# A change to a kernel

A Trainium2 kernel in Tile. Each change is traced through the code before it is run; then its result is given, and at the end why.

## The kernel

This version passes the check below. Parts that the changes do not touch are left out, as marked.

~~~python
import math
from contextlib import ExitStack
from itertools import chain
import numpy as _np
import concourse.bass as bass
import concourse.tile as tile
from concourse import mybir
from concourse._compat import with_exitstack
from concourse.masks import make_identity
F32 = mybir.dt.float32
F32R = mybir.dt.float32r
AF = mybir.ActivationFunctionType
# ... lines 13 to 16 left out
P = 128
SH = 256
H = 512
class K:
# ... lines 21 to 24 left out
    def hi(self, eng, dst, src):
        nc = self.nc
        if eng == "a":
            nc.scalar.copy(dst, src)
        elif eng == "v":
            nc.vector.tensor_copy(dst, src)
        else:
            nc.gpsimd.tensor_scalar(dst, src, 1.0, 1.0, ALU.mult, ALU.mult)
    def lo(self, eng, dst, src, hi):
        nc = self.nc
        e = nc.vector if eng == "v" else nc.gpsimd
        e.tensor_tensor(dst, src, hi.bitcast(F32), ALU.subtract)
    def split(self, hi, lo, src, e1="a", e2="v"):
        self.hi(e1, hi, src)
        self.lo(e2, lo, src, hi)
# ... lines 40 to 45 left out
def layer0(k, B, ident, xn, xT, cT, wq, wk, wv, woT, alpha, zout):
    tc, nc = k.tc, k.nc
    scale = 1.0 / math.sqrt(H)
    with ExitStack() as ctx:
        wp = ctx.enter_context(tc.tile_pool(name="l0w", bufs=1, reuse_waits="tile"))
# ... lines 51 to 55 left out
        with tc.tile_pool(name="l0s", bufs=2, reuse_waits="tile") as sp:
            for (a, b, dh, dl) in ((wk, wq, MTh, MTl), (wv, woT, WVh, WVl)):
                hl = []
                for nm, src in (("a", a), ("b", b)):
                    f = sp.tile([P, 4, H], F32, tag="wf", name="wf")
                    nc.sync.dma_start(f, src.rearrange("(c p) h -> p c h", p=P))
                    h_ = sp.tile([P, 4, H], F32R, tag="wh" + nm, name="wh")
                    l_ = sp.tile([P, 4, H], F32R, tag="wl" + nm, name="wl")
# ... lines 64 to 71 left out
        ip = ctx.enter_context(tc.tile_pool(name="l0i", bufs=2, reuse_waits="tile"))
        sp = ctx.enter_context(tc.tile_pool(name="l0t", bufs=2, reuse_waits="tile"))
        s2 = ctx.enter_context(tc.tile_pool(name="l0sm", bufs=3, reuse_waits="tile"))
        pp = ctx.enter_context(tc.tile_pool(name="l0p", bufs=2, space=PSUM, reuse_waits="tile"))
        for bp in range(B // 2):
            b0 = 2 * bp
            xc = {}
            for nm, src in (("c", cT), ("x", xT)):
# ... lines 80 to 82 left out
                h_ = ip.tile([P, 4, 2, SH], F32R, tag=nm + "h", name="inh")
                l_ = ip.tile([P, 4, 2, SH], F32R, tag=nm + "l", name="inl")
# ... lines 85 to 94 left out
            for bb in range(2):
                b = b0 + bb
                uh = sp.tile([P, 2, H], F32R, name="uh"); ul = sp.tile([P, 2, H], F32R, name="ul")
                for st in range(2):
                    ps = gp.tile([P, H], F32, tag="g", name="g")
                    sl = slice(st * P, st * P + P)
                    k.mm3(ps, [(ch[:, c, bb, sl], cl[:, c, bb, sl], WVh[:, c], WVl[:, c]) for c in range(4)])
                    k.split(uh[:, st], ul[:, st], ps)
                S = pp.tile([P, 2, SH], F32, tag="S", name="S")
                for it in range(2):
                    sl = slice(it * P, it * P + P)
# ... lines 106 to 108 left out
                nb = s2.tile([P, 2], F32, name="nb")
                nc.vector.tensor_scalar(nb, mx, -scale, None, ALU.mult)
                sm = s2.tile([P, 2], F32, name="sm")
# ... lines 112 to 118 left out
                T = pp.tile([P, 2, SH], F32, tag="T", name="T")
# ... lines 120 to 124 left out
                xr = s2.tile([P, 2, H], F32, name="xr")
                nc.sync.dma_start(xr, xn[b].rearrange("(t p) h -> p t h", p=P))
                z = s2.tile([P, 2, H], F32, name="z")
                for it in range(2):
                    ps = gp.tile([P, H], F32, tag="g", name="g")
                    sl = slice(it * P, it * P + P)
# ... lines 131 to 133 left out
def layer1(k, B, ident, z, u, w, woT, bo, rwb, zout):
    tc, nc = k.tc, k.nc
    NP = 8
    NU = (B // 2) * NP
    ET = mybir.EngineType
    with ExitStack() as ctx:
        E = ctx.enter_context
# ... lines 141 to 146 left out
        with tc.tile_pool(name="l1zz", bufs=1, reuse_waits="tile") as zzp:
            zz = zzp.tile([64, 512], F32, name="zz")
            nc.vector.memset(zz, 0.0)
            for i in range(2):
                for bb in range(2):
                    for h in range(2):
                        r = 64 + 2 * bb + h
                        nc.scalar.copy(X2s[i][64:128, bb, h], zz)
                        nc.vector.tensor_scalar(K2s[i][64:128, bb, h], ident[64:128, r:r + 1].broadcast_to((64, 512)), -1.0, None, ALU.mult)
        xp = pool(name="l1x", bufs=2)
# ... lines 157 to 160 left out
        bot = op.tile([P, 2], F32, name="bot", bufs=1); nc.sync.dma_start(bot, bo)
# ... lines 162 to 166 left out
        sm = pool(name="l1s", bufs=2)
# ... lines 168 to 172 left out
        U, A, posts = {}, {}, []
# ... lines 174 to 178 left out
        def acts(bp, q):
            d = A[bp]
            f, c = d["f", q], q % 2
            h_ = zp.tile([P, 2, 512], F32R, tag=f"{q}h", name="zh")
            l_ = zp.tile([P, 2, 512], F32R, tag=f"{q}l", name="zl")
            k.split(h_, l_, f, "a", "v" if q % 2 or bp == 0 else "p")
            d[q] = h_, l_
            if q == 0:
                d["acc"] = ap_.tile([P, 2, 2, 512], F32, tag="acc", name="acc")
            if q < 2:
                nc.scalar.activation(d["acc"][:, c], f, AF.Identity, bias=bot[:, c:c + 1])
# ... lines 190 to 192 left out
        def weights(un, t, eng="pp"):
# ... lines 194 to 196 left out
            for i in range(2):
                k.split(wh[:, i], wl[:, i], wf[:, i], *eng)
            U[un]["w", t] = wh, wl
        def gemm(un, t, i, part):
# ... lines 201 to 214 left out
            if i == 0:
                if t == 0:
                    d["X1"], d["X2"] = xp.tile([P, 2, 2, 512], F32R, tag="X1", name="X1"), X2s[un % 2]
                elif t == 1:
                    d["K1"], d["K2"] = xp.tile([P, 2, 2, 512], F32R, tag="K1", name="K1"), K2s[un % 2]
                else:
                    d["VT"] = vp.tile([P, 2, 512], F32, tag="VT", name="VT", bufs=1)
            bias = lambda h: rb[h * 64:h * 64 + 64, un % NP:un % NP + 1]
            def act():
                if t == 2:
                    nc.scalar.copy(d["VT"][:, :, hs], ps)
                for h in range(2 if t < 2 else 0):
                    src = ps[h * 64:h * 64 + 64]
                    if t == 0:
                        nc.scalar.activation(d["X1"][0:64, :, h, hs], src, AF.Identity, bias=bias(h))
                    else:
                        nc.scalar.copy(d["K1"][0:64, :, h, hs], src)
            def rest():
                for h in range(2):
                    src = ps[h * 64:h * 64 + 64]
                    if t == 0:
                        nc.vector.scalar_tensor_tensor(d["X1"][64:128, :, h, hs], src, bias(h), d["X1"][0:64, :, h, hs].bitcast(F32), ALU.add, ALU.subtract)
                    else:
                        nc.vector.tensor_tensor(d["K2"][0:64, :, h, hs], src, d["K1"][0:64, :, h, hs].bitcast(F32), ALU.subtract)
                if i == 1:
                    a_, b_ = (d["X2"][0:64], d["X1"][0:64]) if t == 0 else (d["K1"][64:128], d["K1"][0:64])
                    for bb in range(2):
                        k.hi("p", a_[:, bb], b_[:, bb].bitcast(F32))
            posts.append((act, rest if t < 2 else None))
        def turn_v(un, bb):
# ... lines 245 to 248 left out
            v = d["V", bb] = vp.tile([P, 4, P], F32, tag="V", name="V")
            posts.append((lambda: nc.scalar.copy(v, ps), None))
        def row_max(un, m):
            d = U[un]
            bb, h, it = m // 2 % 2, m % 2, m // 4
            if m == 0:
                d["mc"] = sm.tile([P, 4, 4], F32, name="mc")
            ps = p_s.tile([P, 512], F32, tag="s", name="s")
            nc.tensor.matmul(ps, d["X1"][:, bb, h, it * P:it * P + P], d["K1"][:, bb, h], start=True, stop=True)
            nc.vector.tensor_reduce(d["mc"][:, it, 2 * bb + h:2 * bb + h + 1], ps, AX.X, ALU.max)
        def max_rows(un):
            d = U[un]
            pm = p_s.tile([4, 512], F32, tag="s", name="pm")
            for it in range(4):
                nc.tensor.transpose(pm[:, it * P:it * P + P], d["mc"][:, it], ident)
            for bb in range(2):
                for h in range(2):
                    nc.scalar.copy(d["X2"][64:68, bb, h], pm)
        def probs(un, s):
# ... lines 268 to 271 left out
                d["P", s // 2] = ppl.tile([P, 2, 512], F32, tag="P", name="Pt")
# ... lines 273 to 275 left out
            ins = nc.scalar.activation(d["P", s // 2][:, h], ps, AF.Exp, scale=0.125)
            if un == NU - 1 and s >= 12:
                k.mark["a" if s < 15 else "a2"] = getattr(ins, "ins", ins)
        def pv(un, g):
            d = U[un]
            bb, j = divmod(g, 4)
            if j == 0:
                d["pav"] = p_a.tile([P, 512], F32, tag="av", name="pav")
            pav, Pt = d["pav"], d["P", g]
            for h in range(2):
                nc.tensor.matmul(pav[h * 64:h * 64 + 64], d["V", bb][:, j, h * 64:h * 64 + 64], Pt[:, h], start=(j == 0), stop=(j == 3))
            if j == 1:
                d["Q", bb] = ppl.tile([P, 2, 512], F32, tag="Q", name="Q", bufs=2)
                ins = nc.vector.tensor_tensor(d["Q", bb], d["P", g - 1], Pt, ALU.add)
                if un == NU - 1 and bb == 1:
                    k.mark["v"] = getattr(ins, "ins", ins)
            elif j > 1:
                nc.vector.tensor_tensor(d["Q", bb], d["Q", bb], Pt, ALU.add)
            if j == 3:
                av = d["av", bb] = ap_.tile([P, 512], F32, tag="av", name="av", bufs=3)
                posts.append((lambda: nc.scalar.copy(av, pav), None))
# ... lines 297 to 299 left out
        def wo_split(un):
            wo = U[un]["wo"] = [op.tile([P, SH], F32R, tag=n, name=n) for n in ("woh", "wol")]
            k.split(*wo, U[un]["wof"], "p", "p")
        def sums(un):
# ... lines 304 to 307 left out
            def spread():
                ss = ap_.tile([P, 512], F32, tag="av", name="ss", bufs=3)
                nc.scalar.copy(ss, ps)
# ... lines 311 to 313 left out
                rr = sm.tile([P, 16], F32, tag="rr", name="rr")
                nc.sync.dma_start(rr, d1.rearrange("r (q c) -> (r q) c", c=16))
                d["rr"] = rr
            posts.append((spread, None))
        def sums2(un):
            d = U[un]
            r2 = sm.tile([P, 16], F32, tag="r2", name="r2")
# ... lines 321 to 327 left out
        def sums_now(un, bb):
# ... lines 329 to 333 left out
            r = sm.tile([P, 8], F32, tag="r2", name="r2")
            nc.vector.reciprocal(r, ps)
            D = ppl.tile([P, 2, 512], F32, tag="P", name="D")
            for h in range(2):
                for it in range(4):
                    nc.vector.tensor_scalar(D[:, h, it * P:it * P + P], ident, r[:, 4 * h + it:4 * h + it + 1], None, ALU.mult)
# ... lines 340 to 346 left out
        def heads(un, bb, eng="ap"):
            d = U[un]
            an = d["av", bb]
            nc.vector.tensor_tensor(an, an, d["r", bb], ALU.mult)
            d["a", bb] = [ap_.tile([P, 512], F32R, tag=n, name=n, bufs=1) for n in ("ah", "al")]
            k.split(*d["a", bb], an, *eng)
        def outproj(un, bb, ot):
# ... lines 354 to 358 left out
            posts.append((lambda: nc.vector.tensor_tensor(acc[:, ot, bb], acc[:, ot, bb], po, ALU.add), None))
        def centre(bp, bb):
# ... lines 361 to 366 left out
            def post():
                for ot in range(2):
                    x = acc[:, ot, bb]
                    ins = nc.vector.tensor_tensor(x, x, ps, ALU.subtract)
# ... lines 371 to 373 left out
            posts.append((None, post))
        def variance(bp, bb):
# ... lines 376 to 380 left out
            if bb == 0:
                d["va"] = sm.tile([P, 8], F32, tag="va", name="va", bufs=1)
            posts.append((None, lambda: nc.vector.tensor_copy(d["va"][:, 4 * bb:4 * bb + 4], ps)))
        def deviation(bp):
            va = A[bp]["va"]
            nc.scalar.activation(va, va, AF.Sqrt, bias=k.eps)
            nc.vector.reciprocal(va, va)
        def spread_dev(bp, bb):
            d = A[bp]
            D = d["D", bb] = ppl.tile([P, 2, 4, P], F32, tag="P", name="D")[:, 0]
            for it in range(4):
                nc.vector.tensor_scalar(D[:, it], ident, d["va"][:, 4 * bb + it:4 * bb + it + 1], None, ALU.mult)
        def normed(bp, bb):
# ... lines 394 to 396 left out
            def post():
                for ot in range(2):
                    x = d["acc"][:, ot, bb]
                    nc.vector.tensor_tensor(x, x, ps.rearrange("p q c -> p (q c)"), ALU.mult)
                nc.sync.dma_start(zout[2 * bp + bb].rearrange("(t p) l -> p t l", p=P), d["acc"][:, :, bb])
            posts.append((None, post))
# ... lines 403 to 416 left out
        for un in range(-1, NU + 1):
# ... lines 418 to 421 left out
            for s in range(16):
                todo, posts = posts, []
                for f, _ in todo:
                    if f:
                        f()
                if s < 7:
                    for _, f in todo:
                        if f:
                            f()
                if prv and s == 0:
                    pv(un - 1, 7)
                    posts.pop()[0]()
# ... lines 434 to 452 left out
                if cur and s >= 2 and s % 2 == 0:
                    pv(un, s // 2 - 1)
                if s >= 7:
                    for _, f in todo:
                        if f:
                            f()
                if prv and not end:
                    if s == 1:
                        sums(un - 1)
# ... lines 462 to 528 left out
def ln_rows(k, pool, dst, src, n):
    nc = k.nc
    mv = pool.tile([P, n, 2], F32, tag="mv", name="mv")
    for i in range(n):
        st = pool.tile([P, 6], F32, tag="st", name="st")
        nc.vector.bn_stats(st, src[i])
        nc.vector.bn_aggr(mv[:, i], st)
    sd = pool.tile([P, n], F32, tag="sd", name="sd")
    nc.scalar.activation(sd, mv[:, :, 1], AF.Sqrt, bias=k.eps)
    rd = pool.tile([P, n], F32, tag="rd", name="rd")
    nc.vector.reciprocal(rd, sd)
    for i in range(n):
        nc.vector.tensor_scalar(dst[i], src[i], mv[:, i, 0:1], rd[:, i:i + 1], ALU.subtract, ALU.mult)
def attention(k, B, ident, xin, xout, wq, wk, wv, wo, bq, bk, bv, bo, lns, lnb, mask, kvT):
    tc, nc = k.tc, k.nc
    HD = 32
    scale = 1.0 / math.sqrt(HD)
    self_kv = kvT is None
    NB = B // 2
    with ExitStack() as ctx:
        E = ctx.enter_context
        sp = E(tc.tile_pool(name="atp", bufs=4, reuse_waits="tile"))
        ip = E(tc.tile_pool(name="ati", bufs=1, reuse_waits="tile"))
        sm = E(tc.tile_pool(name="atm", bufs=4, reuse_waits="tile"))
        cp = E(tc.tile_pool(name="atc", bufs=1, reuse_waits="tile"))
        hl = E(tc.tile_pool(name="ath", bufs=1, reuse_waits="tile"))
        cp2 = E(tc.tile_pool(name="atd", bufs=1, reuse_waits="tile"))
        qp = E(tc.tile_pool(name="atq", bufs=2, reuse_waits="tile"))
        xp = E(tc.tile_pool(name="atx", bufs=2, reuse_waits="tile"))
        pg = E(tc.tile_pool(name="atg", bufs=2, space=PSUM, reuse_waits="tile"))
        p_s = E(tc.tile_pool(name="ats", bufs=2, space=PSUM, reuse_waits="tile"))
        p_a = E(tc.tile_pool(name="ata", bufs=1, space=PSUM, reuse_waits="tile"))
        S, masks = {}, {}
        def load_in(bp):
            d = S[bp] = {}
# ... lines 564 to 579 stand in the diff
            nc.sync.dma_start(t, a.broadcast_to((P, H)))
            return t
        def col(nm, a):
            t = cp2.tile([P, 4], F32, name=nm)
            nc.sync.dma_start(t, a)
            return t
        s_, b_ = row("lns", lns), row("lnb", lnb)
        def pre(eng, ins):
            if eng in k.mark:
                tc.add_manual_dep(k.mark[eng], getattr(ins, "ins", ins).name, mybir.DependencyInfo(mybir.DependencyClass.NoSync, mybir.DependencyReason.DATA))
        def weight(name, src):
            h_, l_ = [(cp2 if name == "wv" else cp).tile([P, 4, H], F32R, name=name + e) for e in "hl"]
            s3 = src.rearrange("(c p) n -> p c n", p=P)
            for c0 in (0, 2):
                f = sp.tile([P, 2, H], F32, tag="T", name="wst")
                nc.sync.dma_start(f, s3[:, c0:c0 + 2])
                for c in (c0, c0 + 1):
                    ins = nc.scalar.copy(h_[:, c], f[:, c - c0])
                    if name != "wv":
                        pre("a", ins)
                    k.lo("v" if name == "wv" else "p", l_[:, c], f[:, c - c0], h_[:, c])
            return h_, l_
        W = {}
        def stats(bp, tks):
            d = S[bp]
            if "mv" not in d:
                d["mv"] = sm.tile([P, 4, 2], F32, tag="mv", name="mv", bufs=2)
            for tk in tks:
                st = sm.tile([P, 6], F32, tag="st", name="st")
                for ins in (nc.vector.bn_stats(st, d["xi"][:, tk]), nc.vector.bn_aggr(d["mv"][:, tk], st)):
                    if bp == 0:
                        pre("v", ins)
            if 3 in tks:
                d["sd"] = sm.tile([P, 4], F32, tag="sd", name="sd", bufs=2)
                ins = nc.scalar.activation(d["sd"], d["mv"][:, :, 1], AF.Sqrt, bias=k.eps)
                if bp == 0:
                    pre("a2", ins)
        def norm(bp, tks):
            d = S[bp]
            if 0 in tks:
                d["rd"] = sm.tile([P, 4], F32, tag="rd", name="rd", bufs=2)
                nc.vector.reciprocal(d["rd"], d["sd"])
            rd = d["rd"]
            for tk in tks:
                x = d["xi"][:, tk]
                ins = nc.vector.tensor_scalar(x, x, d["mv"][:, tk, 0:1], rd[:, tk:tk + 1], ALU.subtract, ALU.mult)
                if bp == 0:
                    pre("v2", ins)
                nc.gpsimd.tensor_tensor(x, x, s_, ALU.mult)
                nc.gpsimd.tensor_tensor(x, x, b_, ALU.add)
        def turn(bp, tk):
            d = S[bp]
            if tk == 0:
                d["x"] = [hl.tile([P, 4, 512], F32R, tag=n, name=n) for n in ("xh", "xl")]
                if self_kv:
                    d["kv"] = d["x"]
            ps = pg.tile([P, 4, P], F32, tag="g", name="g")
            for c in range(4):
# ... lines 638 to 651 stand in the diff
            os_ = slice(t * P, t * P + P)
            ps = pg.tile([P, 2, SH], F32, tag="g", name="g")
            k.mm3(ps, [(W[nm][0][:, c, os_], W[nm][1][:, c, os_], xh[:, c], xl[:, c]) for c in range(4)])
            T = d[nm, t] = qp.tile([96, 2, 4, SH], F32R, tag=nm, name=nm)
            bias = q_ if nm == "q" else k_
            r0 = 64 if nm == "q" else 32
            def act():
                for h in range(4):
                    hs = slice(32 * h, 32 * h + 32)
                    nc.scalar.activation(T[0:32, :, h], ps[hs], AF.Identity, bias=bias[hs, t:t + 1])
            def rest():
                for h in range(4):
                    hs = slice(32 * h, 32 * h + 32)
# ... lines 665 to 678 stand in the diff
            sl = slice(tk * P, tk * P + P)
            ps = pg.tile([P, H], F32, tag="g", name="g")
            for c in range(4):
                nc.tensor.matmul(ps, d["av", c][:, sl], W["o"][:, c], start=(c == 0), stop=(c == 3))
# ... lines 683 to 695 stand in the diff
            ps = d["S", u] = p_s.tile([P, 2, 2, SH], F32, tag="S", name="S")
            for h2 in range(2):
                for it in range(2):
                    h = 2 * hp + h2
                    nc.tensor.matmul(ps[:, h2, it], d["q", t][:, bb, h, it * P:it * P + P], d["k", t][:, bb, h], start=True, stop=True)
# ... lines 701 to 719 stand in the diff
            nc.vector.reciprocal(r, d["sums", u])
            for i in range(4):
                sl = d["T", u][:, i // 2, i % 2]
                nc.gpsimd.tensor_scalar(sl, sl, r[:, i:i + 1], 1.0, ALU.mult, ALU.mult)
        def flip(u, h2):
            d = S[u[0]]
            Tp = p_a.tile([P, 2, SH], F32, tag="T", name="Tp")
# ... lines 727 to 734 stand in the diff
                return
            d = S[bp]
            if bb == 0:
                d["av", t] = xp.tile([P, 512], F32, tag="av", name="av", bufs=7)
            pa = p_a.tile([P, SH], F32, tag="av", name="pa")
            for jt in range(2):
                for h in range(4):
                    o = t * P + 32 * h
                    nc.tensor.matmul(pa[32 * h:32 * h + 32], d["v", 2 * bb + jt][:, o:o + 32], d["PT", (bp, t, bb, h // 2), h % 2][:, jt],
                                     start=(jt == 0), stop=(jt == 1), tile_position=(0, 32 * h))
            nc.scalar.activation(d["av", t][:, bb * SH:bb * SH + SH], pa, AF.Identity, bias=v_[:, t:t + 1])
# ... lines 746 to 792 stand in the diff
                if r in (-3, 1, 5, 9):
                    todo.append(qk(bp, (r + 3) // 4, "k"))
                if r in (-2, 0, 2, 4):
                    todo.append(value(bp, r // 2 + 1))
                o = (20, 21, 22, 23) if last else (20, 22, 24, 30)
                if r + 2 in o:
# ... lines 799 to 811 stand in the diff
    with ExitStack() as ctx:
        E = ctx.enter_context
        cp = E(tc.tile_pool(name="mlc", bufs=1, reuse_waits="tile"))
        st = E(tc.tile_pool(name="mlst", bufs=3, reuse_waits="tile"))
        xp = E(tc.tile_pool(name="mlx", bufs=1, reuse_waits="tile"))
        sm = E(tc.tile_pool(name="mlm", bufs=4, reuse_waits="tile"))
        hp = E(tc.tile_pool(name="mlh", bufs=3, reuse_waits="tile"))
        pg = E(tc.tile_pool(name="mlg", bufs=4, space=PSUM, reuse_waits="tile"))
        p_o = E(tc.tile_pool(name="mlo", bufs=1, space=PSUM, reuse_waits="tile"))
        rows = lambda x, bp: x[2 * bp:2 * bp + 2].rearrange("b (t p) e -> p (b t) e", p=P)
        X, W1, W2, q_ = {}, {}, {}, []
        def load(dst, src):
            if q_:
                with tc.issue_after(q_[-1]):
                    ins = nc.sync.dma_start(dst, src)
            else:
                ins = nc.sync.dma_start(dst, src)
            q_.append(getattr(ins, "ins", ins))
        def load_in(bp):
            X["xi"] = xp.tile([P, 4, H], F32, tag="xi", name="xi")
            load(X["xi"], rows(xin, bp))
        def normed(bp):
            ln_rows(k, sm, [X["xi"][:, tk] for tk in range(4)], [X["xi"][:, tk] for tk in range(4)], 4)
        def turn(bp, tk):
            if tk == 0:
                X[bp] = [xp.tile([P, 4, 512], F32R, tag=n, name=n, bufs=2) for n in ("xh", "xl")]
            ps = pg.tile([P, 4, P], F32, tag="g", name="g")
            for c in range(4):
                nc.tensor.transpose(ps[:, c], X["xi"][:, tk, c * P:c * P + P], ident)
            xa = hp.tile([P, 4, P], F32, tag="gl", name="xa", bufs=2)
            for c in range(4):
                nc.scalar.activation(xa[:, c], ps[:, c], AF.Identity, bias=b_[:, c:c + 1], scale=s_[:, c:c + 1])
            k.split(X[bp][0][:, :, tk * P:tk * P + P], X[bp][1][:, :, tk * P:tk * P + P], xa, "p", "v")
        load_in(0)
# ... lines 846 to 851 left out
        def weight1(q):
            W1[q] = [cp.tile([P, 4, 512], F32R, name=f"w1{e}{q}") for e in "hl"]
            for c0 in (0, 2):
                f = st.tile([P, 2, 512], F32, tag="w", name="wst")
                load(f, w1.rearrange("(c p) n -> p c n", p=P)[:, c0:c0 + 2, q * 512:q * 512 + 512])
                for c in (c0, c0 + 1):
                    k.split(W1[q][0][:, c], W1[q][1][:, c], f[:, c - c0], "a", "v")
        def weight2(f0):
            W2[f0] = [cp.tile([P, 2, H], F32R, name=f"w2{e}{f0}") for e in "hl"]
            f = st.tile([P, 2, 512], F32, tag="w", name="wst")
            load(f, w2.rearrange("(c p) n -> p c n", p=P)[:, 2 * f0:2 * f0 + 2])
            for c in range(2):
                k.split(W2[f0][0][:, c], W2[f0][1][:, c], f[:, c], "a", "p")
        weight1(0)
        normed(0)
        for tk in range(4):
# ... lines 868 to 870 left out
        for bp in range(NB):
            xh, xl = X[bp]
            po = [p_o.tile([P, H], F32, tag=f"o{tk}", name="po") for tk in range(4)]
            def second(f, hh, hl):
                wh, wl = (w[:, f % 2] for w in W2[f // 2])
                for tk in range(4):
                    sl = slice(tk * P, tk * P + P)
                    for q, (a, b) in enumerate(((hh, wh), (hh, wl), (hl, wh))):
                        nc.tensor.matmul(po[tk], a[:, sl], b, start=(f == 0 and q == 0), stop=(f == 15 and q == 2))
            prev = []
            for f in range(16):
# ... lines 882 to 886 left out
                nc.scalar.activation(g, ps, AF.Gelu_apprx_tanh, bias=b1t[:, f:f + 1])
                hh = hp.tile([P, 512], F32R, tag="hh", name="hh")
                hl = hp.tile([P, 512], F32R, tag="hl", name="hl")
                k.split(hh, hl, g, "v", "v")
                prev.append((f, hh, hl))
# ... lines 892 to 904 left out
                if f == 6:
                    xr = xp.tile([P, 4, H], F32, tag="xr", name="xr")
                    load(xr, rows(xin, bp))
                    for tk in range(4):
                        nc.gpsimd.tensor_tensor(xr[:, tk], xr[:, tk], b2t, ALU.add)
            for q in prev:
                second(*q)
            for tk in range(4):
                nc.vector.tensor_tensor(xr[:, tk], xr[:, tk], po[tk], ALU.add)
                nc.scalar.dma_start(rows(xout, bp)[:, tk], xr[:, tk])
def shift(k, dst, xa, st):
    nc = k.nc
    nc.vector.tensor_tensor(dst[:, :, 1:], xa[:, :, :SH - 1], xa[:, :, 1:], ALU.subtract)
    nc.vector.tensor_tensor(dst[:, :, 0], st, xa[:, :, 0], ALU.subtract)
def pmul(k, dst, a, b, op=ALU.mult):
    k.nc.gpsimd.tensor_tensor(dst, a, b, op)
def layer3a(k, B, ident, xin, gout, oout, st0, s0, w):
    tc, nc = k.tc, k.nc
    with ExitStack() as ctx:
        E = ctx.enter_context
        cp = E(tc.tile_pool(name="tmc", bufs=1, reuse_waits="tile"))
        pg = E(tc.tile_pool(name="tmg", bufs=5, space=PSUM, reuse_waits="tile"))
        def const(nm, a):
            t = cp.tile(list(a.shape), F32, name=nm)
            nc.sync.dma_start(t, a)
            return t
        xp = E(tc.tile_pool(name="tmx", bufs=2, reuse_waits="tile"))
        ap_ = E(tc.tile_pool(name="tma", bufs=2, reuse_waits="tile"))
        bp_ = E(tc.tile_pool(name="tmb", bufs=3, reuse_waits="tile"))
        sm = E(tc.tile_pool(name="tms", bufs=4, reuse_waits="tile"))
# ... lines 935 to 937 left out
        def load_x(b):
            xi = xp.tile([P, 2, H], F32, tag="xi", name="xi")
# ... lines 940 to 945 left out
        rows = lambda n: w[n].rearrange("(c p) n -> p c n", p=P)
        m1 = const("m1", rows("maa_w1"))
        f = xp.tile([P, 2, H], F32, tag="xi", name="f3")
# ... lines 949 to 952 left out
        k.split(m2h[:, 0], m2l[:, 0], f[:, 0], "a", "v")
        k.split(m2h[0:32, 1], m2l[0:32, 1], f[0:32, 1], "a", "v")
        t1 = const("t1", rows("td_w1"))
        t2 = const("t2w", w["td_w2"])
        WR = {n: const(n, rows(n)) for n in ("Wv", "Wk", "Wr", "Wg")}
# ... lines 958 to 960 left out
        S, later = {}, []
        def mix(b, j):
            q, r0 = divmod(32 * j, P)
            rs = slice(r0, r0 + 32)
            (xxh, xxl), out = S[b]["xx"], []
            for c2 in range(2):
                ps = pg.tile([P, 2, SH], F32, tag="g", name="g")
                for e in range(2):
                    cs = slice((2 * c2 + e) * P, (2 * c2 + e) * P + P)
                    for i, (a, b_) in enumerate(((m2h, xxh), (m2h, xxl), (m2l, xxh))):
                        nc.tensor.matmul(ps[:, e], a[rs, q, cs], b_[rs, q], start=(i == 0), stop=(i == 2), tile_position=(r0, 0))
                out.append(ps)
            S[b]["ps", j] = out
        def mixed(b, j):
            d, x = S[b], ap_.tile([P, 4, SH], F32, tag="mx", name="mx", bufs=3)
            for c in range(4):
                nc.vector.scalar_tensor_tensor(x[:, c], d["ps", j][c // 2][:, c % 2], ms[:, j, c:c + 1], d["sx"][:, c], ALU.add, ALU.mult)
            for c2 in range(2):
                cc = slice(2 * c2, 2 * c2 + 2)
                pmul(k, x[:, cc], x[:, cc], d["xa"][:, cc], ALU.add)
# ... lines 981 to 989 left out
        def keep(b, nm, n, j, c2):
            if c2 == 0:
                S[b][nm] = ap_.tile([P, 4, SH], F32, tag=nm, name=nm)
            nc.scalar.copy(S[b][nm][:, 2 * c2:2 * c2 + 2], project(b, n, j, c2))
        def proj(b, r):
# ... lines 995 to 999 left out
            elif r == -5:
                xi = d["xi"]
                ln_rows(k, sm, [xi[:, it] for it in range(2)], [xi[:, it] for it in range(2)], 2)
            elif r == -4:
                xi, xa = d["xi"], ap_.tile([P, 4, SH], F32, name="xa")
                d["xa"] = xa
                for it in range(2):
# ... lines 1007 to 1009 left out
                    for c in range(4):
                        nc.scalar.activation(xa[:, c, it * P:it * P + P], ps[:, c], AF.Identity, bias=lnb[:, c:c + 1], scale=lnw[:, c:c + 1])
            elif r == -3:
                xa, sx = d["xa"], ap_.tile([P, 4, SH], F32, name="sx")
                d["sx"] = sx
                nc.vector.tensor_tensor(sx[:, :, 1:], xa[:, :, :SH - 1], xa[:, :, 1:], ALU.subtract)
                nc.vector.tensor_tensor(sx[:, :, 0], stt[:, b], xa[:, :, 0], ALU.subtract)
                x = ap_.tile([P, 4, SH], F32, tag="mx", name="mx", bufs=3)
                for c in range(4):
                    nc.vector.scalar_tensor_tensor(x[:, c], sx[:, c], mx_[:, c:c + 1], xa[:, c], ALU.mult, ALU.add)
                d["xt"] = []
                for q, (o0, n) in enumerate(((0, 128), (128, 32))):
# ... lines 1022 to 1024 left out
                    t = xp.tile([P, SH], F32, tag="t", name="t")
                    nc.scalar.activation(t[:n], ps[:n], AF.Tanh)
                    d["xt"].append(t)
            elif r == -2:
# ... lines 1029 to 1031 left out
                for q, n in ((0, 128), (1, 32)):
                    k.split(xxh[:n, q], xxl[:n, q], d["xt"][q][:n], "a", "v")
# ... lines 1034 to 1039 left out
            elif r == 1:
# ... lines 1041 to 1043 left out
                later.append((d["vv"].rearrange("(c p) t -> p c t", p=P), d["v"]))
# ... lines 1045 to 1055 left out
            elif r == 5:
# ... lines 1057 to 1060 left out
                d["xw"] = xp.tile([P, SH], F32, tag="t", name="t")
                nc.scalar.activation(d["xw"][:64], ps[:64], AF.Tanh)
                keep(b, "r", "Wr", 3, 1)
            elif r == 6:
                wT = d["w"] = ap_.tile([P, 4, SH], F32, name="wT")
                for c2 in range(2):
# ... lines 1067 to 1070 left out
                    for e in range(2):
                        c = 2 * c2 + e
                        nc.scalar.activation(wT[:, c], ps[:, e], AF.Exp, bias=td[:, c:c + 1])
                nc.scalar.activation(wT, wT, AF.Exp, scale=-1.0)
            if r in (6, 7):
                if r == 6:
                    d["g"] = xp.tile([P, 4, SH], F32, tag="g", name="g", bufs=1)
                nc.scalar.activation(d["g"][:, 2 * (r - 6):2 * (r - 6) + 2], project(b, "Wg", 4, r - 6), AF.Silu)
                if r == 7:
                    later.append((gout[b].rearrange("(c p) t -> p c t", p=P), d["g"]))
        def load_A(b, c):
            A = S[b]["A", c] = bp_.tile([P, 16, SH], F32, tag="A", name="A", bufs=3)
# ... lines 1083 to 1085 left out
        def kv(b, c, q):
            A = S[b]["A", c][:, 8 * q:8 * q + 8]
            pmul(k, A, A, S[b]["k"][:, c].unsqueeze(1).broadcast_to((P, 8, SH)))
        def bonus(b, c):
            d = S[b]
            rw = d["rw", c] = p_r.tile([P, 2, SH], F32, tag="rw", name="rw")
            nc.scalar.copy(rw[:, 0], d["r"][:, c])
            nc.scalar.copy(rw[:, 1], d["w"][:, c])
            ruk = xp.tile([P, SH], F32, tag="ruk", name="ruk")
            nc.vector.scalar_tensor_tensor(ruk, rw[:, 0], u_[:, c:c + 1], d["k"][:, c], ALU.mult, ALU.mult)
# ... lines 1096 to 1098 left out
        def scan(b, c, q):
            d = S[b]
            A = d["A", c][:, 8 * q:8 * q + 8]
            r_, w_, s_ = d["rw", c][:, 0], d["rw", c][:, 1], d["s"][:, c, 8 * q:8 * q + 8]
            nc.vector.scalar_tensor_tensor(A[:, :, 0], s_, d["w"][:, c, 0:1], A[:, :, 0], ALU.mult, ALU.add)
            for j in range(8):
                nc.vector.tensor_tensor_scan(A[:, j], w_, A[:, j], 0.0, ALU.mult, ALU.add)
            R = d["R", c, q] = bp_.tile([P, 8, SH], F32, tag="R", name="R", bufs=2)
            nc.vector.tensor_scalar(R[:, :, 0], s_, d["r"][:, c, 0:1], None, ALU.mult)
            nc.vector.tensor_tensor(R[:, :, 1:], A[:, :, :SH - 1], r_[:, 1:].unsqueeze(1).broadcast_to((P, 8, SH - 1)), ALU.mult)
        def reduce(b, c, q):
            d = S[b]
            if q == 0:
                d["po", c] = p_o.tile([P, SH], F32, tag="o", name="po")
                cv = d["cv", c] = xp.tile([P, SH], F32, tag="cv", name="cv")
                nc.vector.tensor_tensor(cv, d["v"][:, c], d["pc", c], ALU.mult)
# ... lines 1115 to 1118 left out
            if q == 1:
                for g in range(4):
                    nc.tensor.matmul(po[32 * g:32 * g + 32], pm[:, g], cv, start=False, stop=True, tile_position=(0, 32 * g))
                oT = d["oT", c] = xp.tile([P, SH], F32, tag="oT", name="oT")
                nc.scalar.copy(oT, po)
        def store(b, c):
# ... lines 1125 to 1127 left out
            if c == 0:
                S[b]["on"] = xp.tile([P, 2, H], F32, tag="xi", name="on")
            on = S[b]["on"]
            for it in range(2):
                nc.scalar.copy(on[:, it, c * P:c * P + P].rearrange("p (h m g) -> p h m g", h=8, m=4), pt[:, it].rearrange("p (g m h) -> p h m g", h=8, m=4))
            if c == 3:
                later.append((oout[b].rearrange("(t p) e -> p t e", p=P), on))
        unit = lambda n: (n // 8, n % 8 // 2, n % 2)
        E(tc.manual_schedule(engines={mybir.EngineType.Pool, mybir.EngineType.DVE, mybir.EngineType.PE}))
        NS = 8 * B
        for n in range(-14, NS + 3):
            if -4 <= n < NS - 4 and n % 2 == 0:
                load_A(*unit(n + 4)[:2])
            if -2 <= n < NS - 2:
                kv(*unit(n + 2))
            while later:
                nc.gpsimd.dma_start(*later.pop(0))
            if 0 < n <= NS:
                reduce(*unit(n - 1))
            if 1 < n <= NS + 1 and n % 2 == 1:
                store(*unit(n - 2)[:2])
            if -1 <= n < NS - 1 and n % 2 == 1:
                bonus(*unit(n + 1)[:2])
# ... lines 1151 to 1154 left out
            if 0 <= n < NS:
                scan(*unit(n))
def layer3b(k, B, ident, xin, gin, oin, xout, st0, w):
    tc, nc = k.tc, k.nc
    NB = B // 2
    with ExitStack() as ctx:
        E = ctx.enter_context
        pool = lambda **a: E(tc.tile_pool(reuse_waits="tile", **a))
        cp = pool(name="cmc", bufs=1)
        xp = pool(name="cmx", bufs=2)
        wp = pool(name="cmw", bufs=1)
        yp = pool(name="cmy", bufs=2)
        sm = pool(name="cms", bufs=4)
        pf = pool(name="cmf", bufs=3, space=PSUM)
        pg = pool(name="cmg", bufs=5, space=PSUM)
        S = {}
        def load(bp, tk):
            d = S.setdefault(bp, {})
            b, ts_ = 2 * bp + tk // 2, slice(tk % 2 * P, tk % 2 * P + P)
            o = d["o", tk] = xp.tile([P, 32, 16], F32, tag="og", name="og", bufs=3)
            nc.sync.dma_start(o.rearrange("p h j -> p (h j)"), oin[b, ts_])
            gT = d["g", tk] = xp.tile([P, 4, P], F32, tag="gT", name="gT", bufs=3)
            nc.sync.dma_start(gT, gin[b].rearrange("(c p) t -> p c t", p=P)[:, :, ts_])
            if tk == 0:
                d["x1"] = xp.tile([P, 4, H], F32, tag="x1", name="x1")
            nc.sync.dma_start(d["x1"][:, tk], xin[b, ts_])
        for tk in range(2):
            load(0, tk)
        def const(nm, a):
            t = cp.tile(list(a.shape), F32, name=nm)
# ... lines 1185 to 1188 left out
        rows = lambda n: w[n].rearrange("(c p) n -> p c n", p=P)
        Wo = const("Wo", rows("Wo"))
        WR = {}
        def weight(n):
            h_ = wp.tile([P, 4, H], F32R, name=n + "h")
            l_ = wp.tile([P, 4, H], F32R, name=n + "l")
            for c0 in (0, 2):
                f = xp.tile([P, 2, H], F32, tag="wst", name="wst")
                nc.sync.dma_start(f, rows(n)[:, c0:c0 + 2])
                for c in range(2):
                    k.split(h_[:, c0 + c], l_[:, c0 + c], f[:, c], "a", "p")
                yield
            WR[n] = h_, l_
            yield
        def norm(bp, tk):
            d = S[bp]
            o, gT = d["o", tk], d["g", tk]
            bc = lambda a: a.unsqueeze(2).broadcast_to((P, 32, 16))
            mu = sm.tile([P, 32], F32, tag="mu", name="mu")
            nc.vector.tensor_reduce(mu, o, AX.X, ALU.add)
            nc.vector.tensor_scalar(mu, mu, 1.0 / 16, None, ALU.mult)
            nc.vector.tensor_tensor(o, o, bc(mu), ALU.subtract)
            sq = xp.tile([P, 32, 16], F32, tag="sq", name="sq")
            nc.scalar.activation(sq, o, AF.Square)
            va = sm.tile([P, 32], F32, tag="va", name="va")
            nc.vector.tensor_reduce(va, sq, AX.X, ALU.add)
            nc.scalar.activation(va, va, AF.Sqrt, bias=k.eps, scale=1.0 / 16)
            rv = sm.tile([P, 32], F32, tag="rv", name="rv")
            nc.vector.reciprocal(rv, va)
            nc.vector.tensor_tensor(o, o, bc(rv), ALU.mult)
            of = o.rearrange("p h j -> p (h j)")
            ps = pf.tile([P, 4, P], F32, tag="f", name="f")
            for c in range(4):
                nc.tensor.transpose(ps[:, c], of[:, c * P:c * P + P], ident)
            y = d["y", tk] = xp.tile([P, 4, P], F32, tag="y", name="y")
            for c in range(4):
                nc.scalar.activation(y[:, c], ps[:, c], AF.Identity, bias=gb[:, c:c + 1], scale=gw[:, c:c + 1])
            pmul(k, y, y, gT)
# ... lines 1227 to 1300 left out
        for bp in range(NB):
# ... lines 1302 to 1306 left out
def tile_kernel(ctx, tc, *aps):
    a = dict(zip(_ORDER, aps))
    B = 8
    nc = tc.nc
    k = K(tc)
    cp = ctx.enter_context(tc.tile_pool(name="const", bufs=1))
# ... lines 1313 to 1332 left out
def _layouts(i):
# ... lines 1334 to 1341 left out
    B = x.shape[0]
# ... lines 1343 to 1374 left out
def kernel(**inputs):
# ... lines 1376 to 1382 left out
    for name, v in _layouts(inputs).items():
# ... lines 1384 to 1386 left out
        args.append(nc.dram_tensor(f"in_{name}_dram", v.shape, _mybir.dt.from_np(v.dtype), kind="ExternalInput").ap())
    _ORDER.append("out")
    args.append(nc.dram_tensor("out_0_dram", (8, SH, H), F32, kind="ExternalOutput").ap())
# ... lines 1390 to 1393 left out
~~~

## The check

Each version is built for the chip and then run in the instruction-level simulator with its race detector on. The run must end, and the outputs must be finite and agree with the reference within bounds. A version can fail by a data race, a semaphore race, a deadlock, NaN or inf, wrong values, a read of memory that it has not written, or a refusal by the build. The simulator fills memory that was never written with NaN and refuses most reads of bytes that still belong to an earlier tile. Tile gives a tile its slot at its first write; tiles of one tag take their slots in the order in which the code first writes them, while other ready work may be reordered; a deadlock over slots is found when the kernel is built.

## Change 1, to the kernel above

~~~diff
--- before.py
+++ after.py
@@ -564,16 +564,18 @@
             xi = d["xi"] = ip.tile([P, 4, H], F32, tag="xi", name="xi")
             for bb in range(2):
                 nc.sync.dma_start(xi[:, 2 * bb:2 * bb + 2], xin[2 * bp + bb].rearrange("(t p) e -> p t e", p=P))
-        def get_mask(b):
+        def load_mask(b):
             key = b if mask.shape[0] > 1 else 0
             if key not in masks:
-                n = 2 if mask.shape[0] > 1 else 1
-                m = xp.tile([P, 2, SH], F32, tag="mk", name="mk", bufs=n)
+                m = xp.tile([P, 2, SH], F32, tag="mk", name="mk", bufs=min(2, mask.shape[0]))
                 nc.sync.dma_start(m, mask[key].rearrange("(t p) j -> p t j", p=P))
-                c = xp.tile([P, 2, SH], F32, tag="mc", name="mc", bufs=n)
-                nc.gpsimd.tensor_scalar(c, m, 1.0, 10000.0 / scale, ALU.subtract, ALU.mult)
-                masks[key] = (m, c)
-            return masks[key]
+                masks[key] = [m]
+            masks[b] = masks[key]
+        def mask_term(b):
+            if len(masks[b]) == 1:
+                c = xp.tile([P, 2, SH], F32, tag="mc", name="mc", bufs=min(2, mask.shape[0]))
+                nc.vector.tensor_scalar(c, masks[b][0], 1.0, 10000.0 / scale, ALU.subtract, ALU.mult)
+                masks[b].append(c)
         load_in(0)
         def row(nm, a):
             t = ip.tile([P, H], F32, name=nm)
@@ -638,14 +640,14 @@
                 nc.tensor.transpose(ps[:, c], d["xi"][:, tk, c * P:c * P + P], ident)
             sl = slice(tk * P, tk * P + P)
             h_, l_ = d["x"][0][:, :, sl], d["x"][1][:, :, sl]
-            return lambda: k.hi("a", h_, ps), lambda: k.lo("v", l_, ps, h_)
+            return "now", lambda: k.hi("a", h_, ps), lambda: k.lo("v", l_, ps, h_)
         def load_kv(bp, c):
             d = S[bp]
             if c == 0:
                 d["kv"] = [xp.tile([P, 4, 2, SH], F32R, tag=n, name=n, bufs=1).rearrange("p c b s -> p c (b s)") for n in ("kh", "kl")]
             f = xp.tile([P, 2, SH], F32, tag="kf", name="kf")
             nc.sync.dma_start(f, kvT[2 * bp:2 * bp + 2, c * P:c * P + P].rearrange("b p s -> p b s"))
-            return None, lambda: k.split(d["kv"][0][:, c], d["kv"][1][:, c], f.rearrange("p b s -> p (b s)"), "p", "p")
+            return "kv", None, lambda: k.split(d["kv"][0][:, c], d["kv"][1][:, c], f.rearrange("p b s -> p (b s)"), "p", "p")
         def qk(bp, t, nm):
             d = S[bp]
             xh, xl = d["x"] if nm == "q" else d["kv"]
@@ -665,14 +667,14 @@
                     nc.vector.scalar_tensor_tensor(T[r0:r0 + 32, :, h], ps[hs], bias[hs, t:t + 1], T[0:32, :, h].bitcast(F32), ALU.add, ALU.subtract)
                 for bb in range(2):
                     k.hi("p", T[96 - r0:128 - r0, bb], T[0:32, bb].bitcast(F32))
-            return act, rest
+            return "qk", act, rest
         def value(bp, tk):
             d = S[bp]
             sl = slice(tk * P, tk * P + P)
             ps = pg.tile([P, H], F32, tag="g", name="g")
             k.mm3(ps, [(d["kv"][0][:, c, sl], d["kv"][1][:, c, sl], W["v"][0][:, c], W["v"][1][:, c]) for c in range(4)])
             V = d["v", tk] = xp.tile([P, H], F32, tag="V", name="V", bufs=6)
-            return lambda: nc.scalar.copy(V, ps), None
+            return "v", lambda: nc.scalar.copy(V, ps), None
         def outproj(bp, tk):
             d = S[bp]
             b, r0 = 2 * bp + tk // 2, tk % 2 * P
@@ -683,13 +685,13 @@
             xr = d["xr", tk]
             def post():
                 nc.vector.tensor_tensor(xr, xr, ps, ALU.add)
-                nc.scalar.dma_start(xout[b, r0:r0 + P], xr)
-            return None, post
+                nc.sync.dma_start(xout[b, r0:r0 + P], xr)
+            return "o", None, post
         def load_xr(bp, tk):
             b, r0 = 2 * bp + tk // 2, tk % 2 * P
-            xr = S[bp]["xr", tk] = xp.tile([P, H], F32, tag="xr", name="xr")
+            xr = S[bp]["xr", tk] = xp.tile([P, H], F32, tag="xr", name="xr", bufs=3)
             nc.sync.dma_start(xr, xin[b, r0:r0 + P])
-            return None, lambda: nc.gpsimd.tensor_tensor(xr, xr, bot, ALU.add)
+            return "xr", None, lambda: nc.gpsimd.tensor_tensor(xr, xr, bot, ALU.add)
         def scores(u):
             bp, t, bb, hp = u
             d = S[bp]
@@ -701,19 +703,22 @@
         def soft(u):
             bp, t, bb, hp = u
             d = S[bp]
-            m, c = get_mask(2 * bp + bb)
+            m, c = masks[2 * bp + bb]
             T = d["T", u] = sp.tile([P, 2, 2, SH], F32, tag="T", name="T")
             nc.vector.tensor_tensor(T, d["S", u], m.unsqueeze(1).broadcast_to((P, 2, 2, SH)), ALU.mult)
             mx = sm.tile([P, 4], F32, tag="mx", name="mx")
             for i in range(4):
                 sl = T[:, i // 2, i % 2]
                 nc.vector.tensor_tensor_reduce(sl, sl, c[:, i % 2], 1.0, -3.0e38, ALU.add, ALU.max, mx[:, i:i + 1])
-            nb = sm.tile([P, 4], F32, tag="nb", name="nb")
+            nb = d["nb", u] = sm.tile([P, 4], F32, tag="nb", name="nb")
             nc.vector.tensor_scalar(nb, mx, -scale, None, ALU.mult)
-            sums = d["sums", u] = sm.tile([P, 4], F32, tag="sums", name="sums")
-            for i in range(4):
-                sl = T[:, i // 2, i % 2]
-                nc.scalar.activation(sl, sl, AF.Exp, bias=nb[:, i:i + 1], scale=scale, accum_out=sums[:, i:i + 1])
+        def expo(u, rows):
+            d = S[u[0]]
+            if 0 in rows:
+                d["sums", u] = sm.tile([P, 4], F32, tag="sums", name="sums")
+            for i in rows:
+                sl = d["T", u][:, i // 2, i % 2]
+                nc.scalar.activation(sl, sl, AF.Exp, bias=d["nb", u][:, i:i + 1], scale=scale, accum_out=d["sums", u][:, i:i + 1])
         def scale_p(u):
             d = S[u[0]]
             r = sm.tile([P, 4], F32, tag="r", name="r")
@@ -727,8 +732,8 @@
             for jt in range(2):
                 for it in range(2):
                     nc.tensor.transpose(Tp[:, jt, it * P:it * P + P], d["T", u][:, h2, it, jt * P:jt * P + P], ident)
-            PT = d["PT", u, h2] = xp.tile([P, 2, SH], F32, tag="PT", name="PT", bufs=6)
-            nc.scalar.copy(PT, Tp)
+            d["PT", u, h2] = xp.tile([P, 2, SH], F32, tag="PT", name="PT", bufs=6)
+            return lambda: nc.scalar.copy(d["PT", u, h2], Tp)
         def pv(u):
             bp, t, bb, hp = u
             if hp == 0:
@@ -746,47 +751,62 @@
         unit = lambda n: (n // 16, n % 16 // 4, n % 4 // 2, n % 2)
         NS = 16 * NB
         posts = []
-        for n in range(-13, NS + 13):
+        for n in range(-13, NS + 9):
             if n == -4:
                 ET = mybir.EngineType
                 E(tc.manual_schedule(engines={ET.PE, ET.DVE, ET.Pool, ET.Activation, ET.SP}))
-            todo = []
-            for f, _ in posts:
-                if f:
-                    f()
+            todo, none = [], lambda *_: None
+            ex = (lambda *r: expo(unit(n - 2), r)) if 2 <= n < NS + 2 else none
+            fl = (lambda h2: flip(unit(n - 4), h2)) if 4 <= n < NS + 4 else (lambda h2: none)
             if 0 <= n < NS:
                 scores(unit(n))
-            if 2 < n <= NS + 2:
-                flip(unit(n - 3), 0)
-            if 0 < n <= NS:
+            f0 = fl(0)
+            for f in posts:
+                if f[0] == "now":
+                    f[1]()
+                    f[2]()
+            ex(0, 1)
+            f0()
+            for f in posts:
+                if f[0] != "now" and f[1]:
+                    f[1]()
+            ex(2, 3)
+            if 1 <= n < NS + 1:
                 soft(unit(n - 1))
-            if 1 < n <= NS + 1:
-                scale_p(unit(n - 2))
-            for _, f in posts:
-                if f:
-                    f()
+            if 3 <= n < NS + 3:
+                scale_p(unit(n - 3))
+            for f in posts:
+                if f[0] != "now" and f[2]:
+                    f[2]()
             for bp in range(NB):
                 r = n - 16 * bp
                 last = bp == NB - 1
-                if r == -13 and bp > 0:
+                first = bp == 0
+                if r == -19:
                     load_in(bp)
-                if r == -13 and bp == 0:
+                if r == -13 and first:
                     W["q"] = weight("wq", wq)
                     W["k"] = weight("wk", wk)
                     q_, k_, v_ = col("bq", bq), col("bk", bk), col("bv", bv)
-                if r in (-12, -11):
-                    stats(bp, (0, 1) if r == -12 else (2, 3))
-                if -10 <= r < -6:
-                    norm(bp, (r + 10,))
-                if r == -6 and bp == 0:
+                st = (-12, -11) if first else (-15, -14)
+                if r in st:
+                    stats(bp, (0, 1) if r == st[0] else (2, 3))
+                st = (-10, -9, -8, -7) if first else (-13, -11, -9, -7)
+                if r in st:
+                    norm(bp, (st.index(r),))
+                if r == -6 and first:
                     W["v"] = weight("wv", wv)
                     W["o"] = cp2.tile([P, 4, H], F32, name="wot")
                     nc.sync.dma_start(W["o"], wo.rearrange("(c p) n -> p c n", p=P))
                     bot = cp2.tile([P, H], F32, name="bot")
                     nc.sync.dma_start(bot, bo.broadcast_to((P, H)))
-                if not self_kv and -8 <= r < -4:
-                    todo.append(load_kv(bp, r + 8))
+                if r in (-1, 1):
+                    load_mask(2 * bp + (r + 1) // 2)
+                if r in (0, 2):
+                    mask_term(2 * bp + r // 2)
                 if r in (-6, -5):
+                    if not self_kv:
+                        todo += [load_kv(bp, 2 * r + 12), load_kv(bp, 2 * r + 13)]
                     todo += [turn(bp, 2 * r + 12), turn(bp, 2 * r + 13)]
                 if r in (-4, -1, 3, 7):
                     todo.append(qk(bp, (r + 5) // 4, "q"))
@@ -799,13 +819,12 @@
                     todo.append(load_xr(bp, o.index(r + 2)))
                 if r in o:
                     todo.append(outproj(bp, o.index(r)))
-            if 2 < n <= NS + 2:
-                flip(unit(n - 3), 1)
-            if 3 < n <= NS + 3:
-                pv(unit(n - 4))
+            fl(1)()
+            if 5 <= n < NS + 5:
+                pv(unit(n - 5))
             posts = todo
-        for _, f in posts:
-            f()
+        for f in posts:
+            f[2]()
 def mlp(k, B, ident, xin, xout, w1, b1, w2, b2, lns, lnb):
     tc, nc = k.tc, k.nc
     NB = B // 2
~~~

### Trace

1. The hunks, in order.
- `get_mask` splits into `load_mask` (tag `mk`, DMA) and `mask_term` (tag `mc`, Pool to DVE).
- `turn`, `load_kv`, `qk`, `value`, `outproj` and `load_xr` return kind-tagged triples. The `outproj` store moves from the ACT queue to SP, and `xr` goes from 2 to 3 buffers.
- `soft` loses its Exp part to `expo`; `nb` is kept in `d`.
- `flip` returns its copy out of `Tp`.
- The loop ends at NS+9. Exp, scale, flip and pv run at lags 2, 3, 4 and 5. `load_in` moves to r = -19, with new stats and norm turns, two `load_kv` per turn, and masks at r = -1..2.

2. Is a mask present before `soft` unpacks it? For a bp, `load_mask(2bp)` runs at r=-1 and `mask_term` at r=0; the first `soft` is at r=1. For bb=1 the load is at 1, the term at 2, and unit 2's `soft` at 3. With one mask, `masks[b] = masks[key]` shares the list and `len(...) == 1` stops a second term. With B masks and two slots, mask 2bp is last read by unit 13 at r=14 and reloaded at 15. Mask 2bp+1 is last read at 16 and reloaded at 17. The term at r=16 takes the slot freed after 14. The DVE operands are SBUF fp32, which is legal.

3. Does the softmax chain keep its producers first? Take n=10. `scores(10)` needs the bank pair of unit 8, whose `soft(unit(n - 1))` ran at 9. `ex` handles unit 8, with `nb` from 9. `scale_p` handles unit 7, whose sums were complete at 9. `flip` handles unit 6, scaled at 9. `pv` handles unit 5, whose PT tiles were written at 9. At n=2, `ex(0, 1)` creates sums for unit 0 and `ex(2, 3)` fills the rest before `scale_p` at 3. No read precedes its write.

4. Can tag `T` with four slots lock under the manual order? At n=10 `soft` writes T for unit 9; units 8, 7 and 6 are live. The slot wanted is unit 5's, whose last read, flip half 1, stands at the end of n=9. Four tiles fit four slots. The later flip half 1 of unit 6 is not needed for this write.

5. PT has six slots. Unit 4 writes two at n=8, unit 5 two at 9, and unit 6 two at 10, before `pv(unit 5)` closes n=10. Exactly six are live. Unit 7's first copy at 11 comes after that pv on PE. `Tp` has one bank: `f0()` copies half 0 on ACT before `fl(1)` writes, and `fl(1)()` copies at once. For the `Tp` bank, PE's second flip waits only for an ACT copy already issued ahead of it.

6. Can ACT, DVE and PE form a ring in one turn? ACT issues now-copies, `ex(0, 1)`, `f0`, acts, `ex(2, 3)`. DVE issues now-subtractions, `soft`, reciprocal, rests. The `f0` copy needs only PE's flip, which follows `scores(n)`; both depend on turn n-1. Rests wait for acts of the same turn, and those wait for nothing later on DVE. PE's new `pg` tiles come after the evacuations. No ring is found.

7. Two `pg` slots: turns -6 and -5 issue two transposed tiles each. Value 3 at r=4 meets the previous bp's outproj at its 20, making two. Value 0 at r=-2 meets an earlier outproj at its 30, again two. All are evacuated in the next turn. PSUM banks are 2 + 4 + 2 = 8, unchanged.

8. q and k tags: q tiles are first written at r=-3, 0, 4, 8 and k at -2, 2, 6, 10. q t=2 at 4 takes t=0's slot, last read by scores at 3; next bp's t=1 at 16 follows scores 15. These hold.

9. V has six slots and pv is one turn later. Bb=0 is last read for unit 13 at r=18. The next bp writes V at 15, 17, 19, 21; the third needs V0's slot at 19, one turn after 18. It fits. `av` is first written at 6, 10, 14, 18 and then 22, 26, 30, 34. Outproj tk=3 at 30 precedes the eighth tile at 34, so seven suffice.

10. Outproj reads `av` for bb=0 after pv at 18 and for bb=1 after pv at 20; the readers are at 20, 22 and then 24, 30, or for the last bp 20, 21 and then 22, 23. The columns exist. For the last bp, `xr` loads run at 18, 19, 20, 21. The store of tk=0 is issued in the posts of 21, ahead of the fourth load on SP, so three slots fit. The `bot` add for tk=3 is at 22 and outproj at 23. With NS=64 the last n is 72, where r=24 for bp=3, so the final store is emitted there; the trailing loop is empty.

11. `load_in(1)` runs at n=-3 into the single `xi`. Bp 0's last transposes are at n=-5. Bp 2's load at 13 follows bp 1's transposes at 11. Stats at -15, -14, then norms at -13, -11, -9, -7 finish before the turn at -6. `xh` is last read at r=9 and rewritten at 11.

12. `load_kv` pairs use two `kf` slots; the second pair at r=-5 follows the posts that read the first. All four chunks are split by r=-4 and first read at -3. The next bp's Pool writes at 11 follow the read at 9. In `todo`, c=0 creates `d["kv"]` first.

13. Space: `xr` adds 2048 bytes. Cross attention with B masks in bytes: sp 16384, xi and rows 12288, wq/wk 32768, xh/xl 16384, wv/wot/bot 26624, qp 32768. Xp is masks 8192, kh/kl 16384, kf 4096, V 12288, xr 6144, PT 12288, av 14336, i.e. 73728. The sum is 210944. Small tiles (st 128, mv/sd/rd 192, mx/nb/sums/r 512) and three columns of 32 bring it to 211872. The identity adds 512, giving 212384. The Trainium skill's SBUF page leaves about 208 KiB usable, so a few hundred bytes remain. The rest of the `const` pool and the actual mask shape are in left-out lines; with one mask 4096 bytes come back.

14. Store on SP: the DMA waits for the DVE add. That add depends on PE's outproj and Pool's `bot` add, both issued earlier, and on no later SP load. Tile supplies the completion waits.

15. Weighing: no printed line shows a failure. The riskiest access is the PT write at lag 4 with six slots filled, closed by `pv(unit(n - 5))` at the end of the same turn. The residual doubt is the narrow SBUF margin, a refusal by the build if hidden constants exceed it. The forecast is a pass.

Verdict before the run: it passes the check (chance of passing: 80 in 100).

### Result

The version passed the check.

## Why change 1 passed

A near version deadlocked:

~~~text
DeadlockException: Deadlock detected!
Tile xi_18002 (needed by I-18003, InstDMACopy from kernel.py::566) is waiting for a slot of tag 'xi' (without tag= or offset=, a tile's tag is its name) of pool 'ati' (bufs=1); all of that tag's slots are held by xi_17826.
Tile xr_17737 (needed by I-17738, InstDMACopy from kernel.py::693) is waiting for a slot of tag 'xr' (without tag= or offset=, a tile's tag is its name) of pool 'atx' (bufs=2); all of that tag's slots are held by xr_17699, xr_17727.
If the tiles on a line above must be live at the same time, raise bufs= for their tag or give some of them another tag.
  line 1409, in kernel: with _tile.TileContext(nc) as tc:
~~~

From that version to this one:

~~~diff
--- before.py
+++ after.py
@@ -690,5 +690,5 @@
         def load_xr(bp, tk):
             b, r0 = 2 * bp + tk // 2, tk % 2 * P
-            xr = S[bp]["xr", tk] = xp.tile([P, H], F32, tag="xr", name="xr")
+            xr = S[bp]["xr", tk] = xp.tile([P, H], F32, tag="xr", name="xr", bufs=3)
             nc.sync.dma_start(xr, xin[b, r0:r0 + P])
             return "xr", None, lambda: nc.gpsimd.tensor_tensor(xr, xr, bot, ALU.add)
~~~

The tightest place is the `xr` tag in the last bp, where `o` is `(20, 21, 22, 23)` and the loads come at r = 18, 19, 20 and 21. Outproj 0 is traced at 20, but its `post`, with the add and `nc.sync.dma_start(xout[b, r0:r0 + P], xr)`, runs among the posts of 21. From n = -4 SP is in `manual_schedule`, so loads and stores keep code order there.

With two slots, the third load at 20 needs the slot of tk = 0. The store that frees it stands behind that load on SP, so neither proceeds. The message reports `xr` with `bufs=2`, both slots held by `xr_17699` and `xr_17727`, and `xr_17737` waiting. That this is the load at 20 is likely, since the message gives no turn. The `xi` line is likely a consequence.

`bufs=3` gives the third load a free slot. The fourth, at 21, follows the store of tk = 0 in that turn's posts. The passing kernel before the change had two slots but stored by `nc.scalar.dma_start(xout[b, r0:r0 + P], xr)`, so the waiting SP load did not block the store.

The rule is a slot wait ahead of its own release on a fixed queue; it comes from the code and the message.

On a chip. No chip run of this version is shown, and a pass in the simulator leaves that open.

The trace in hindsight. The forecast was right. Step 10 decided it: loads at 18, 19, 20, 21 and the store of tk=0 "ahead of the fourth load on SP, so three slots fit". It did not say that two slots would lock. Step 15 names the PT write as riskiest; its six slots do hold, while the near version's run shows `xr` as a place where one slot fewer locks. Step 13's sum recounts to 212384 bytes with a few hundred left, but it rests on left-out lines for the rest of `const` and for the mask shape. The pass settles that this build has the space and finds no slot cycle; it does not show which mask case applied.

To carry over. When a store moves onto the manually ordered queue that also loads its tag, count the tag's loads issued before the first freeing store, in the most crowded (here the last) iteration. The tag needs at least that many slots.
